# A change to a kernel

A Trainium2 kernel in raw Bass. Each change is traced through the code before it is run; then its result is given, and at the end why.

## The inputs

From the reference program:

~~~python
kernel_name = 'mk_macaron_d4_jaxref_r8_cdd0c4'
~~~

The reference program's inputs, by name, type and shape:

~~~text
L0_attn_x: float32 [16, 256, 128]
L0_attn_wq: float32 [128, 128]
L0_attn_bq: float32 [128]
L0_attn_wk: float32 [128, 128]
L0_attn_bk: float32 [128]
L0_attn_wv: float32 [128, 128]
L0_attn_bv: float32 [128]
L0_attn_wo: float32 [128, 128]
L0_attn_bo: float32 [128]
L0_ffn_router_w: float32 [128, 8]
L0_ffn_router_b: float32 [8]
L0_ffn_w1: float32 [8, 128, 1024]
L0_ffn_b1: float32 [8, 1024]
L0_ffn_w2: float32 [8, 512, 128]
L0_ffn_b2: float32 [8, 128]
L1_attn_Wq: float32 [128, 128]
L1_attn_Wk: float32 [128, 128]
L1_attn_Wv: float32 [128, 128]
L1_attn_Wo: float32 [128, 128]
L1_attn_bo: float32 [128]
L1_ffn_router_w: float32 [64, 128]
L1_ffn_w_gate: float32 [64, 128, 96]
L1_ffn_w_up: float32 [64, 128, 96]
L1_ffn_w_down: float32 [64, 96, 128]
L1_ffn_ws_gate_up: float32 [128, 192]
L1_ffn_ws_down: float32 [96, 128]
L2_attn_W_Q: float32 [128, 1024]
L2_attn_W_K: float32 [128, 1024]
L2_attn_W_V: float32 [128, 1024]
L2_attn_W_fc: float32 [1024, 128]
L2_attn_gamma: float32 [128]
L2_attn_beta: float32 [128]
L2_ffn_Wr: float32 [48, 128]
L2_ffn_W1: float32 [48, 4, 128, 128]
L2_ffn_b1: float32 [48, 4, 128]
L2_ffn_W2: float32 [48, 4, 128, 32]
L2_ffn_b2: float32 [48, 4, 32]
L3_attn_W_q: float32 [128, 128]
L3_attn_W_k: float32 [128, 128]
L3_attn_W_v: float32 [128, 128]
L3_attn_W_o: float32 [128, 128]
L3_ffn_w1_w: float32 [512, 128]
L3_ffn_w1_s: float32 [512]
L3_ffn_w2_w: float32 [512, 128]
L3_ffn_w2_s: float32 [512]
L3_ffn_h1_w: float32 [512, 512]
L3_ffn_h1_s: float32 [512]
L3_ffn_h2_w: float32 [512, 512]
L3_ffn_h2_s: float32 [512]
L3_ffn_w3_w: float32 [128, 512]
L3_ffn_w3_s: float32 [128]
~~~

## The kernel

This version passes the check below. Parts that the changes do not touch are left out, as marked.

~~~python
from contextlib import ExitStack, contextmanager
import concourse.bass as bass
from concourse import mybir
F32 = mybir.dt.float32
BF16 = mybir.dt.bfloat16
U32 = mybir.dt.uint32
ALU = mybir.AluOpType
ACT = mybir.ActivationFunctionType
AX = mybir.AxisListType
P = 128
D = 128
B, N = 16, 256
TOKENS = B * N
TILES = TOKENS // P
CT = 4
CW = CT * P
CHUNKS = TILES // CT
class Signal:
    def __init__(self, sem, ahead):
        self.sem = sem
        self.ahead = ahead
    def past(self, n):
        return n + 1 + self.ahead
class Stage:
# ... lines 25 to 32 left out
    def sig(self, name, ahead=0):
        s = Signal(self.ctx.enter_context(self.nc.semaphore(self.prefix + name)), ahead)
        self.made.append(s)
        return s
# ... lines 37 to 39 left out
    def reset_pool_dmas(self, pool):
        nums = [s.sem.num for s in self.pools]
        pool.dma_reset(range(min(nums), max(nums) + 1))
    def sb(self, name, shape, dt=F32):
        return self.ctx.enter_context(self.nc.sbuf_tensor(self.prefix + name, shape, dt))
    def ps(self, name, shape, dt=F32):
        return self.ctx.enter_context(self.nc.psum_tensor(self.prefix + name, shape, dt))
    def ready(self):
        nums = [s.sem.num for s in self.made]
        self.nc.sync.sem_clear(range(min(nums), max(nums) + 1))
        if self.pools:
            nums = [s.sem.num for s in self.pools]
# ... lines 52 to 62 left out
class Core:
    def __init__(self, nc, ctx, inputs, out):
# ... lines 65 to 67 left out
        def sb(name, shape, dt=F32):
            return ctx.enter_context(nc.sbuf_tensor(name, shape, dt))
# ... lines 70 to 75 left out
        self.ident = sb("ident", [P, P])
# ... lines 77 to 80 left out
        self.xnt = sb("xnt", [P, 2, CW])
        self.all_xn = sb("all_xn", [P, TILES, D])
        self.rows_dram = nc.dram_tensor("rows_dram", (TOKENS, D), F32, kind="Internal").ap()
        self.table_dram = nc.dram_tensor("table_dram", (TOKENS + 64, D + 68), F32, kind="Internal").ap()
        self.acc_dram = nc.dram_tensor("acc_dram", (4 * (TOKENS + 64), D), F32, kind="Internal").ap()
# ... lines 86 to 91 stand in the diff
    s.tp_banks = tp_banks
    s.xn_ready = s.sig("xn_ready")
    s.tp_ready = s.sig("tp_ready", 2)
    s.xnt_ready = s.sig("xnt_ready", 2)
    s.scale_ready = s.sig("scale_ready")
    s.var_ready = s.sig("var_ready")
    s.tp = s.ps("tp", [P, tp_banks, CW])
def ln_scales_dve(dve, core, s, ln_eps=1e-5):
# ... lines 100 to 115 left out
def ln_scales_pool(pool, core, s, chunks=range(CHUNKS)):
# ... lines 117 to 120 left out
def ln_dve(dve, core, s, c, u, copied=None):
# ... lines 122 to 127 left out
        last = dve.tensor_scalar(core.xn[:, u, j, :], core.x[:, bass.ds(t, 1), :],
                                 core.mean[:, bass.ds(t, 1)], core.rstd[:, bass.ds(t, 1)],
                                 ALU.subtract, ALU.mult)
    last.then_inc(s.xn_ready.sem, 1)
def ln_pe(pe, core, s, c, u):
    pe.wait_ge(s.xn_ready.sem, s.xn_ready.past(c))
    pe.wait_ge(s.xnt_ready.sem, s.xnt_ready.past(c - s.tp_banks))
    for j in range(CT):
        last = pe.transpose(s.tp[:, u % s.tp_banks, j * P:(j + 1) * P], core.xn[:, u, j, :], core.ident[:, :])
    last.then_inc(s.tp_ready.sem, 1)
def ln_act(act, core, s, c, u):
    act.wait_ge(s.tp_ready.sem, s.tp_ready.past(c))
    act.activation(core.xnt[:, u, :], s.tp[:, u % s.tp_banks, :], ACT.Copy).then_inc(s.xnt_ready.sem, 1)
def new_sums_dve(dve, core, c, tiles=range(CT)):
    for j in tiles:
        t = c * CT + j
        last = dve.bn_stats(core.sums[:, bass.ds(t, 1), :], core.x[:, bass.ds(t, 1), :])
    return last
def each_pair(eng, first, last, body):
    assert first % 2 == 0 and last % 2 == 0
    with eng.Fori(first // 2, last // 2) as pair:
# ... lines 149 to 156 left out
HEADS = 16
# ... lines 158 to 174 left out
        self.earlier = s.sb("earlier", [P, P])
# ... lines 176 to 179 left out
        self.after = s.sb("after", [P, TILES], BF16)
# ... lines 181 to 183 left out
def l0_ffn(core, held, load):
# ... lines 185 to 190 left out
    with stage(nc) as s:
# ... lines 192 to 271 left out
        y_done = s.sig("y_done")
# ... lines 273 to 348 left out
        def _(dve):
# ... lines 350 to 377 left out
            for c in range(CHUNKS):
# ... lines 379 to 385 left out
                dve.tensor_tensor(rows(logits, c * CT, CT), yp[:, 0:CT * EXPERTS].rearrange("p (t e) -> p t e", e=EXPERTS),
                                  rb[:, :].unsqueeze(1).to_broadcast([P, CT, EXPERTS]), ALU.add).then_inc(logits_kept.sem, 1)
# ... lines 388 to 444 left out
            dve.tensor_tensor(slot_id[:, :, 1, :], slot_hot[:, :, :],
                              held.after[:, :].unsqueeze(2).to_broadcast([P, TILES, SLOTS]), ALU.mult).then_inc(tile_ids.sem, 1)
# ... lines 447 to 478 left out
            def add(i):
                dve.wait_ge(y_done.sem, y_done.past(i))
                xi = xg[:, bass.ds(i, 1), 0:D]
                dve.tensor_tensor(xi, yp[:, 0:P].unsqueeze(1), xi, ALU.add).then_inc(y_taken.sem, 1)
# ... lines 483 to 500 left out
        def _(act):
            for c in range(CHUNKS):
                ln_act(act, core, s, c, c % 2)
            def fill_xs(i, u, half, more):
                act.wait_ge(gathered[u].sem, half * 16 + 16 * (more + 1))
# ... lines 506 to 509 left out
            def keep_xst(i, u):
                act.wait_ge(xt_done.sem, xt_done.past(i))
                act.activation(xst[:, u, :], xt, ACT.Copy).then_inc(xst_kept.sem, 1)
# ... lines 513 to 516 left out
            act.activation(slot_id[:, :, 0, :], slot_hot[:, :, :], ACT.Copy, scale=held.part[:, 0:1]).then_inc(part_ids.sem, 1)
# ... lines 518 to 523 left out
            def body(i, u, before, after, half):
# ... lines 525 to 531 left out
                act.activation(ht[:, u, :, :], htp[:, u, :, :], ACT.Copy, scale=0.5).then_inc(ht_kept.sem, 1)
# ... lines 533 to 542 left out
        def _(pe):
# ... lines 544 to 546 left out
            for c in range(CHUNKS):
                if c + 1 < CHUNKS:
                    ln_pe(pe, core, s, c + 1, 1 - c % 2)
                pe.wait_ge(s.xnt_ready.sem, s.xnt_ready.past(c))
# ... lines 551 to 574 left out
            def turn(i, u):
                pe.wait_ge(xs_ready.sem, xs_ready.past(i))
                pe.wait_ge(xst_kept.sem, xst_kept.past(i - 1))
                pe.transpose(xt, xs[:, u, 0:D], core.ident[:, :]).then_inc(xt_done.sem, 1)
# ... lines 579 to 610 left out
def l0_attn(core):
    nc, w = core.nc, core.w
    NT = N // P
# ... lines 614 to 617 left out
    with stage(nc) as s:
# ... lines 619 to 637 left out
        ot = s.sb("ot", [P, NT, P])
# ... lines 639 to 646 left out
        filled = s.sig("filled")
# ... lines 648 to 651 left out
        xnt_ready = s.sig("xnt_ready")
# ... lines 653 to 659 left out
        o_ready = s.sig("o_ready")
        o_turned = s.sig("o_turned")
        ot_kept = s.sig("ot_kept")
        y_done = s.sig("y_done")
        x_added = s.sig("x_added")
# ... lines 665 to 755 left out
            def add(b):
                xs = rows(core.x, b * NT, NT)
                dve.wait_ge(y_done.sem, y_done.past(b))
                dve.tensor_tensor(xs, xs, back[:, 1, :, :], ALU.add).then_inc(x_added.sem, 1)
                dve.drain()
                for t in range(NT):
                    dve.bn_stats(core.sums[:, bass.ds(b * NT + t, 1), :], core.x[:, bass.ds(b * NT + t, 1), :])
# ... lines 763 to 823 left out
        def _(pe):
# ... lines 825 to 851 left out
            def out_product(b):
                pe.wait_ge(ot_kept.sem, ot_kept.past(b))
                for t in range(NT):
                    pe.matmul(back[:, 1, t, :], ot[:, t, :], wo[:, :], start=True, stop=False)
                    last = pe.matmul(back[:, 1, t, :], ones_b[:, :], bias3[:, 3 * P:4 * P], start=False, stop=True)
                last.then_inc(y_done.sem, 1)
# ... lines 858 to 884 left out
def l1_ffn(core):
    nc, w = core.nc, core.w
    EXPERTS, _, F = w["L1_ffn_w_gate"].shape
    CAP = 64
    PAIRS = EXPERTS // 2
    TOP = 8
    RING = 4
    HALF = TILES // 2
    ROUNDS = CAP // TOP
    GROUP = 4
# ... lines 895 to 899 left out
    with stage(nc) as s:
# ... lines 901 to 937 left out
        both = s.sb("both", [EXPERTS, 2 * CAP])
# ... lines 939 to 955 left out
        tp = s.ps("tp", [P, 2, CW])
# ... lines 957 to 969 left out
        xnt_ready = s.sig("xnt_ready")
# ... lines 971 to 998 left out
        y_done = s.sig("y_done")
# ... lines 1000 to 1097 left out
        def _(dve):
# ... lines 1099 to 1195 left out
            pairs = lambda t: t[:, :].rearrange("p (n u) -> p u n", u=2)
# ... lines 1197 to 1237 left out
        def _(act):
# ... lines 1239 to 1250 left out
            def exp(c):
                act.wait_ge(shifted.sem, shifted.past(c))
                here = table_rows[:, c * CT:(c + 1) * CT, D:D + EXPERTS]
# ... lines 1254 to 1388 left out
def l1_attn(core):
# ... lines 1390 to 1392 left out
    with stage(nc) as s:
# ... lines 1394 to 1398 left out
        kn = s.sb("kn", [P, CT, P])
        qt = s.sb("qt", [P, CT, P])
# ... lines 1401 to 1421 left out
        y_done = s.sig("y_done")
        x_added = s.sig("x_added", 1)
# ... lines 1424 to 1434 left out
        def _(dve):
# ... lines 1436 to 1443 left out
            def invert(c, u):
                dve.wait_ge(exp_done.sem, exp_done.past(2 * c + 1))
                dve.reciprocal(ksum[:, u, :], ksum[:, u, :])
                dve.reciprocal(qsum[:, u, :], qsum[:, u, :])
                dve.drain()
                dve.tensor_scalar(ksum[:, u, :], ksum[:, u, :], CTX_SCALE, None, ALU.mult)
# ... lines 1450 to 1512 left out
        def _(pe):
# ... lines 1514 to 1533 left out
            def body(c, u, ahead=2):
# ... lines 1535 to 1562 left out
                last.then_inc(y_done.sem, 1)
# ... lines 1564 to 1568 left out
def l2_ffn(core, held=None):
    nc, w = core.nc, core.w
    EXPERTS, S, _, _ = w["L2_ffn_W1"].shape
    K = D // S
    CAP = int(1.5 * TOKENS / EXPERTS)
# ... lines 1574 to 1576 left out
    LANES = 32
# ... lines 1578 to 1585 left out
    with stage(nc) as s:
# ... lines 1587 to 1608 left out
        before = s.sb("before", [P, CAP // 2])
# ... lines 1610 to 1636 left out
        tp = s.ps("tp", [P, 2, CW])
# ... lines 1638 to 1644 left out
        filled = s.sig("filled")
# ... lines 1646 to 1651 left out
        xnt_ready = s.sig("xnt_ready")
# ... lines 1653 to 1671 left out
        y_done = s.sig("y_done")
# ... lines 1673 to 1684 left out
        def _(sp):
# ... lines 1686 to 1692 left out
            sp.wait_ge(filled.sem, 1)
# ... lines 1694 to 1711 left out
            def move(g):
                sp.wait_ge(best_found.sem, best_found.past(g))
                sp.dma_start(other[0:LANES, :, :], lists[LANES:2 * LANES, :, :]).then_inc(moved.sem, 16)
                sp.dma_start(other[2 * LANES:3 * LANES, :, :], lists[3 * LANES:P, :, :]).then_inc(moved.sem, 16)
            def move2(g):
                sp.wait_ge(sorted_ready.sem, sorted_ready.past(g))
                sp.dma_start(other2[:, :, :], merge[2 * LANES:3 * LANES, 1, :, :]).then_inc(moved2.sem, 16)
            move(0)
            move2(0)
            for n in range(EXPERTS - RING):
                sp.wait_ge(y_done.sem, y_done.past(n))
# ... lines 1723 to 1734 left out
        def _(pool):
            ln_scales_pool(pool, core, s, range(2))
            pool.memset(zero[:, :, :], 0.0).then_inc(filled.sem, 1)
# ... lines 1738 to 1744 left out
            def gather(n):
                if n in (0, LANES):
                    pool.wait_ge(index_ready.sem, index_ready.past(n // LANES))
# ... lines 1748 to 1768 left out
        def _(dve):
# ... lines 1770 to 1815 left out
            def sort_step(j):
                n = 3 * LANES
                far = CAP // 2 >> j
                def half(buf, field, side):
# ... lines 1820 to 1861 left out
            def place(g):
                dve.wait_ge(slots_turned.sem, slots_turned.past(g))
                first, count = GROUPS[g]
                here = slice(first, first + count)
# ... lines 1866 to 1902 left out
            for q in range(4):
                dve.wait_ge(acc_loaded[q].sem, 32)
                c8 = slice(q * 8, (q + 1) * 8)
# ... lines 1906 to 1910 left out
        def _(act):
            act.wait_ge(wr_turned.sem, 1)
            act.activation(wr[:, 0:EXPERTS], lp[:, 0, 0:EXPERTS], ACT.Copy)
            act.activation(wr[:, EXPERTS:2 * LANES], lp[:, 0, 0:2 * LANES - EXPERTS], ACT.Copy)
            act.activation(b1[:, :, :], lp[:, 1, 0:S * EXPERTS].rearrange("p (j e) -> p j e", e=EXPERTS), ACT.Copy).then_inc(wr_kept.sem, 1)
            def keep_logits(i):
                act.wait_ge(routed.sem, routed.past((i // 2 + 1) * CHUNKS - 2 + i % 2))
                act.activation(lt[:, i // 2, i % 2, :], lp[:, i, :], ACT.Copy).then_inc(logits_kept.sem, 1)
            for c in range(CHUNKS):
                act.wait_ge(tp_ready.sem, tp_ready.past(c))
                act.activation(xnt[:, c, :], tp[:, c % 2, :], ACT.Copy).then_inc(xnt_ready.sem, 1)
            for i in range(4):
                keep_logits(i)
            if held:
                for (m, ob, _, _), loaded in zip(held.mats, raw_loaded):
                    act.wait_ge(loaded.sem, 32)
                    for o in range(ob):
                        last = act.activation(raw[m][:, o, :], raw[m][:, o, :], ACT.Copy, scale=scl[m][:, o:o + 1])
                    last.then_inc(raw_scaled.sem, 1)
                n = 0
                for m, ob, width, half in held.mats:
                    for o in range(ob if width > P else 1):
                        act.wait_ge(raw_turned.sem, raw_turned.past(n))
                        to = held.wt[m][:, 0, :].rearrange("p (q i) -> p q i", q=4) if width == P else held.wt[m][:, :, o * P:(o + 1) * P]
                        act.activation(to, hu[:, n % 2, :].rearrange("p (q i) -> p q i", q=4), ACT.Copy, scale=half).then_inc(wt_kept.sem, 1)
# ... lines 1936 to 1939 left out
            def turn(n):
# ... lines 1941 to 1943 left out
                act.activation(xgt[:, n % 2, :], tp[:, 0, 0:P], ACT.Copy).then_inc(xt_kept.sem, 1)
            def gelu(n):
                u = n % 2
                act.wait_ge(h_done.sem, h_done.past(n))
                if n >= 2:
                    act.wait_ge(y_done.sem, y_done.past(n - 2))
# ... lines 1950 to 1952 left out
            def keep(n):
                u = n % 2
                if n in (0, LANES):
                    act.wait_ge(index_ready.sem, index_ready.past(n // LANES))
                act.wait_ge(y_done.sem, y_done.past(n))
                if n >= RING:
                    act.wait_ge(added[u].sem, 16 * ((n - RING) // 2 + 1))
                act.activation(yo[:, n % RING, :].rearrange("p (j c) -> p j c", j=S),
                               lp[:, u, :].rearrange("p (j c) -> p j c", j=S)[:, :, 0:K], ACT.Copy,
# ... lines 1962 to 1974 left out
        def _(pe):
            pe.wait_ge(w_loaded.sem, 32)
            pe.transpose(lp[:, 0, 0:EXPERTS], wr_raw[:, :], core.ident[0:EXPERTS, 0:EXPERTS])
            for j in range(S):
                last = pe.transpose(lp[:, 1, j * EXPERTS:(j + 1) * EXPERTS], b1_raw[:, j * P:(j + 1) * P], core.ident[0:EXPERTS, 0:EXPERTS])
            last.then_inc(wr_turned.sem, 1)
            def turn_x(c):
                pe.wait_ge(xn_ready.sem, xn_ready.past(c))
                if c >= 2:
                    pe.wait_ge(xnt_ready.sem, xnt_ready.past(c - 2))
                for j in range(CT):
                    last = pe.transpose(tp[:, c % 2, j * P:(j + 1) * P], core.all_xn[:, c * CT + j, :], core.ident[:, :])
                last.then_inc(tp_ready.sem, 1)
            def route(g, c):
                lanes = slice(c // 2 * LANES, (c // 2 + 1) * LANES)
                pe.matmul(lp[lanes, 2 * g + c % 2, :], wr[:, g * LANES:(g + 1) * LANES], xnt[:, c, :],
# ... lines 1991 to 1993 left out
            for c in range(CHUNKS):
                if c + 1 < CHUNKS:
                    turn_x(c + 1)
                pe.wait_ge(xnt_ready.sem, xnt_ready.past(c))
# ... lines 1998 to 2000 left out
            def turn_slots(g):
                pe.wait_ge(listed.sem, listed.past(g))
                for a in range(2):
                    last = pe.transpose(slots(g)[:, a, :], final[:, a, :], core.ident[0:LANES, 0:LANES])
                last.then_inc(slots_turned.sem, 1)
            if held:
                n = 0
                for k, (m, ob, width, _) in enumerate(held.mats):
                    pe.wait_ge(raw_scaled.sem, raw_scaled.past(k))
                    for o in range(ob if width > P else 1):
                        pe.wait_ge(wt_kept.sem, wt_kept.past(n - 2))
                        for q in range(4):
                            block_of = raw[m][:, q, :] if width == P else raw[m][:, o, q * P:(q + 1) * P]
                            last = pe.transpose(hu[:, n % 2, q * P:(q + 1) * P], block_of, core.ident[:, :])
# ... lines 2015 to 2022 left out
            def turn(n):
# ... lines 2024 to 2026 left out
                pe.transpose(tp[:, 0, 0:P], xg[:, n % RING, :], core.ident[:, :]).then_inc(xt_done.sem, 1)
# ... lines 2028 to 2036 left out
            def down(n):
# ... lines 2038 to 2044 left out
                pe.matmul(lp[:, u, :].rearrange("p (j c) -> p j c", j=S)[:, :, 0:K], ones_b[:, :],
                          b2[:, n, :].rearrange("p (j c) -> p j c", j=S), start=False, stop=True).then_inc(y_done.sem, 1)
# ... lines 2047 to 2057 left out
def l2_attn(core):
    nc, w = core.nc, core.w
    HV = 64
    PAIRS = w["L2_attn_W_Q"].shape[1] // P
    HALVES = PAIRS * P // CW
    PH = CW // P
# ... lines 2064 to 2069 stand in the diff
        wk = s.sb("wk", [P, PAIRS * P])
        wv = s.sb("wv", [P, PAIRS * P])
        wfc = s.sb("wfc", [P, PAIRS, P])
        gamma = s.sb("gamma", [P, P])
        beta = s.sb("beta", [P, P])
# ... lines 2075 to 2083 stand in the diff
        rm = s.sb("rm", [P, NT, 2])
        rv = s.sb("rv", [P, NT])
        rd = s.sb("rd", [P, NT])
        power = s.sb("power", [P, NT])
        pj = s.ps("pj", [P, 2, CW])
        kn = s.ps("kn", [P, 4, CW])
        y = s.ps("y", [P, 2, NT, P])
        w_loaded = s.sig("w_loaded")
        vectors_loaded = s.sig("vectors_loaded")
        filled = s.sig("filled")
        projected = s.sig("projected")
# ... lines 2095 to 2105 stand in the diff
        rd_ready = s.sig("rd_ready")
        s.ready()
        block = s.ctx.enter_context(nc.Block())
        @block.sync
        def _(sp):
            for t, m in ((wq, "W_Q"), (wk, "W_K"), (wv, "W_V")):
                sp.dma_start(t[:, :], w[f"L2_attn_{m}"]).then_inc(w_loaded.sem, 16)
# ... lines 2113 to 2122 stand in the diff
                pool.wait_ge(rv_ready.sem, rv_ready.past(b))
# ... lines 2124 to 2141 stand in the diff
                    dve.tensor_scalar(r[:, i, t, :], core.x[:, bass.ds(j, 1), :], core.mean[:, bass.ds(j, 1)],
                                      core.rstd[:, bass.ds(j, 1)], ALU.subtract, ALU.mult)
                dve.drain()
                dve.wait_ge(y_done.sem, y_done.past(n))
                dve.tensor_tensor(r[:, i, :, :], r[:, i, :, :], y[:, i, :, :], ALU.add).then_inc(x_added.sem, 1)
                dve.drain()
                for t in range(NT):
                    dve.bn_stats(rs[:, t, :], r[:, i, t, :])
                dve.drain()
                for t in range(NT):
                    dve.bn_aggr(rm[:, t, :], rs[:, t, :])
                dve.drain()
                dve.tensor_scalar(rv[:, :], rm[:, :, 1], 1e-5, None, ALU.add).then_inc(rv_ready.sem, 1)
                dve.wait_ge(rd_ready.sem, rd_ready.past(n))
                for t in range(NT):
                    dve.tensor_scalar(r[:, i, t, :], r[:, i, t, :], rm[:, t, 0:1], rd[:, t:t + 1], ALU.subtract, ALU.mult)
                dve.drain()
                for v, op in ((gamma, ALU.mult), (beta, ALU.add)):
                    dve.tensor_tensor(r[:, i, :, :], r[:, i, :, :], v[:, :].unsqueeze(1).to_broadcast([P, NT, P]), op)
                    dve.drain()
                xs = rows(core.x, n * NT, NT)
                dve.tensor_tensor(xs, xs, r[:, i, :, :], ALU.add)
                dve.drain()
                for t in range(NT):
                    dve.bn_stats(core.sums[:, bass.ds(n * NT + t, 1), :], core.x[:, bass.ds(n * NT + t, 1), :])
# ... lines 2167 to 2218 stand in the diff
                if 0 in pairs:
                    pe.wait_ge(s.xnt_ready.sem, s.xnt_ready.past(c))
                for p in pairs:
                    if p == 1:
                        pe.wait_ge(v_kept.sem, v_kept.past(8 * c - 1))
                    else:
# ... lines 2225 to 2247 stand in the diff
                            pe.wait_ge(v_kept.sem, v_kept.past(8 * c + 4 * i + n - 1))
# ... lines 2249 to 2255 stand in the diff
                        for a in range(2):
                            h = 2 * p + a
# ... lines 2258 to 2286 stand in the diff
            pe.wait_ge(filled.sem, filled.past(0))
# ... lines 2288 to 2319 stand in the diff
        self.HB = self.HID // P
        HB, HID = self.HB, self.HID
        self.mats = [("w1", HB, P, 1.0), ("w2", HB, P, 1.0), ("h1", HB, HID, 1.0), ("h2", HB, HID, 1.0),
                     ("w3", 1, HID, 0.5)]
# ... lines 2324 to 2328 left out
def l3_ffn(core, held, first):
# ... lines 2330 to 2332 left out
    HALF = HB // 2
    LAYERS = ("h1", "h2")
    READS = 7
    with stage(nc) as s:
# ... lines 2337 to 2365 left out
        y_done = s.sig("y_done")
        x_added = s.sig("x_added", 2)
# ... lines 2368 to 2370 left out
        def bank(n):
# ... lines 2372 to 2377 left out
        def _(dve):
# ... lines 2379 to 2390 left out
            def layer(c, k, src):
                b11, b12, b21, b22 = (quad(src, i, n) for i in range(2) for n in range(2))
# ... lines 2393 to 2408 left out
                dve.tensor_tensor(c11[:, :, :], p1[:, :, :], bank(1), ALU.add).then_inc(taken.sem, 1)
                dve.wait_ge(product_done.sem, product_done.past(at + 2))
                dve.tensor_tensor(u2[:, :, :], p1[:, :, :], bank(4), ALU.add).then_inc(taken.sem, 1)
                dve.drain()
                dve.wait_ge(product_done.sem, product_done.past(at + 3))
                dve.tensor_tensor(u3[:, :, :], u2[:, :, :], bank(2), ALU.add).then_inc(taken.sem, 1)
                dve.drain()
                dve.wait_ge(product_done.sem, product_done.past(at + 4))
                dve.tensor_tensor(c22[:, :, :], u3[:, :, :], bank(3), ALU.add).then_inc(taken.sem, 1)
                dve.tensor_tensor(u4[:, :, :], u2[:, :, :], bank(3), ALU.add).then_inc(taken.sem, 1)
                dve.wait_ge(product_done.sem, product_done.past(at + 5))
                dve.tensor_tensor(c21[:, :, :], u3[:, :, :], bank(0), ALU.add).then_inc(taken.sem, 1)
                dve.drain()
                dve.wait_ge(product_done.sem, product_done.past(at + 6))
                dve.tensor_tensor(c12[:, :, :], u4[:, :, :], bank(1), ALU.add).then_inc(taken.sem, 1)
            def body(c, u, more=True):
# ... lines 2425 to 2433 left out
                dve.wait_ge(y_done.sem, y_done.past(c))
                xs = rows(core.x, c * CT, CT)
                dve.tensor_tensor(xs, xs, y[:, u, :, :], ALU.add).then_inc(x_added.sem, 1)
                dve.wait_ge(x_added.sem, x_added.past(c))
# ... lines 2438 to 2442 left out
        def _(act):
            ln_act(act, core, s, 0, 0)
            def body(c, u, more=True):
# ... lines 2446 to 2448 left out
                if more:
                    ln_act(act, core, s, c + 1, 1 - u)
                for k, h in ((0, hb), (1, hc)):
                    act.wait_ge(product_done.sem, product_done.past(14 * c + 7 * k))
                    act.activation(p1[:, :, :], bank(0), ACT.Copy).then_inc(p1_kept.sem, 1)
# ... lines 2454 to 2460 left out
        def _(pe):
            ln_pe(pe, core, s, 0, 0)
            def product(weights, src, n):
                for o in range(HALF):
                    for f in range(HALF):
                        last = pe.matmul(bank(n)[:, o, :], weights[:, f, o * P:(o + 1) * P], src[:, f, :],
                                         start=f == 0, stop=f == HALF - 1)
                last.then_inc(product_done.sem, 1)
            def layer(c, k, src):
                m = LAYERS[k]
                b11, b12, b21, b22 = (quad(src, i, n) for i in range(2) for n in range(2))
                s1, s2, s3, s4 = (mix[m][:, n, :, :] for n in range(4))
                before, now, gelu, ready = 2 * READS * c + READS * (k - 1), 2 * READS * c + READS * k, 8 * c, 8 * c + 4 * k
# ... lines 2474 to 2476 left out
                else:
                    pe.wait_ge(gelu_done.sem, gelu_done.past(gelu))
                    pe.wait_ge(taken.sem, taken.past(before + 5))
# ... lines 2480 to 2482 left out
                else:
                    pe.wait_ge(gelu_done.sem, gelu_done.past(gelu + 2))
                    pe.wait_ge(taken.sem, taken.past(before + 6))
# ... lines 2486 to 2499 left out
            def body(c, u, more=True):
                pe.wait_ge(s.xnt_ready.sem, s.xnt_ready.past(c))
# ... lines 2502 to 2514 left out
                pe.wait_ge(x_added.sem, x_added.past(c - 2))
# ... lines 2516 to 2523 left out
                last.then_inc(y_done.sem, 1)
# ... lines 2525 to 2527 left out
def l3_attn(core):
    nc, w = core.nc, core.w
    NT = N // P
# ... lines 2531 to 2538 left out
    HALF = HEADS // 2
# ... lines 2540 to 2543 left out
    with stage(nc) as s:
# ... lines 2545 to 2563 left out
        den = s.sb("den", [P, NT, HEADS])
        o = s.sb("o", [P, NT, P])
        ot = s.sb("ot", [P, NT, P])
# ... lines 2567 to 2598 left out
        o_turned = s.sig("o_turned", 2)
        o_ready = s.sig("o_ready")
        o_turned2 = s.sig("o_turned2")
        ot_kept = s.sig("ot_kept")
        y_done = s.sig("y_done")
        x_added = s.sig("x_added", 2)
# ... lines 2605 to 2610 left out
        def _(sp):
# ... lines 2612 to 2623 left out
            def load(c, u, i, free=True):
# ... lines 2625 to 2629 left out
                sp.dma_start(kx[0:ROWS, slot, :, :].rearrange("r h t -> r (h t)"),
                             k_dram[slot].rearrange("a d h t -> (a d) (h t)").unsqueeze(1).to_broadcast([TERMS * DH, TERMS, HEADS * N])).then_inc(kq_loaded[slot].sem, 16)
# ... lines 2632 to 2640 left out
            sp.dma_start(kx[ROWS:ALL_ROWS, :, :, :].rearrange("p u h t -> p (u h t)").rearrange("p (n t) -> p n t", t=CW),
                         ones[:, :].unsqueeze(1).to_broadcast([TERMS, SLOTS * HEADS * N // CW, CW])).then_inc(ones_loaded.sem, 16)
# ... lines 2643 to 2682 left out
        def _(dve):
# ... lines 2684 to 2698 left out
            def largest(b, i, n):
                t, pairs = n // HALF, n % HALF
                dve.wait_ge(sa_done.sem, sa_done.past(STEPS * b + n))
                dve.tensor_reduce(mx[:, i, t, 2 * pairs:2 * pairs + 2], sa[:, n % 2, :, :], AX.X, ALU.max).then_inc(max_done.sem, 1)
# ... lines 2703 to 2712 left out
            def normalise(b, t):
                dve.wait_ge(o_turned.sem, o_turned.past(NT * b + t))
                dve.reciprocal(den[:, t, :], mt[:, :, DH])
                dve.drain()
                dve.tensor_tensor(o[:, t, :].rearrange("p (h e) -> p h e", h=HEADS), mt[:, :, 0:DH],
                                  den[:, t, :].unsqueeze(2).to_broadcast([P, HEADS, DH]), ALU.mult).then_inc(o_ready.sem, 1)
            def add(b):
                xs = rows(core.x, b * NT, NT)
                dve.wait_ge(y_done.sem, y_done.past(b))
                dve.tensor_tensor(xs, xs, mb[:, 1, :].rearrange("p (t e) -> p t e", t=NT), ALU.add).then_inc(x_added.sem, 1)
                dve.drain()
                for t in range(NT):
                    dve.bn_stats(core.sums[:, bass.ds(b * NT + t, 1), :], core.x[:, bass.ds(b * NT + t, 1), :])
            dve.memset(ones[:, :], 1.0).then_inc(ones_ready.sem, 1)
            dve.memset(m3[:, :, :, TERMS:, :], 0.0)
            dve.tensor_copy(ident_b[:, :], core.ident[:, :]).then_inc(ident_ready.sem, 1)
# ... lines 2729 to 2742 left out
            def body(c, u, before, after):
                for i in range(2):
                    b = 2 * c + i
                    prev, more = i or before, i == 0 or after
# ... lines 2747 to 2766 left out
        def _(act):
            def keep(c, n):
                act.wait_ge(projected.sem, projected.past(2 * c + n))
                act.wait_ge(split_done.sem, split_done.past(2 * c + n - 2))
                act.activation(proj[:, n, :], pj[:, :], ACT.Copy, scale=1.0 / DH ** 0.5 if n else 1.0).then_inc(pj_kept.sem, 1)
# ... lines 2772 to 2775 left out
            def keep_nm(b, i):
                act.wait_ge(nm_turned.sem, nm_turned.past(b))
                act.activation(nm[:, i, :], nm_ps[:, :], ACT.Copy).then_inc(nm_kept.sem, 1)
            def keep_ob(b, half):
                act.wait_ge(av_done.sem, av_done.past(BURSTS * b + (half + 1) * (BURSTS // 2) - 1))
                act.wait_ge(o_turned.sem, o_turned.past(NT * b - 1))
                act.activation(oc[:, half, :], ob[:, half, :], ACT.Copy).then_inc(ob_kept.sem, 1)
            def keep_ot(b):
                act.wait_ge(o_turned2.sem, o_turned2.past(b))
                act.activation(ot[:, :, :], mb[:, 0, :].rearrange("p (t e) -> p t e", t=NT), ACT.Copy).then_inc(ot_kept.sem, 1)
# ... lines 2786 to 2797 left out
            def body(c, u, before, after):
                for i in range(2):
                    b = 2 * c + i
                    prev, more = i or before, i == 0 or after
# ... lines 2802 to 2822 left out
        def _(pe):
# ... lines 2824 to 2831 left out
            def row_scores(b, slot, n):
                t, pairs = n // HALF, n % HALF
# ... lines 2834 to 2852 left out
            def values(b, u, i, m):
                quad, k = m // 2, m % 2
                half, cols = quad // 2, slice(quad % 2 * N, (quad % 2 + 1) * N)
# ... lines 2856 to 2876 left out
            def out_product(b):
                pe.wait_ge(ot_kept.sem, ot_kept.past(b))
                for t in range(NT):
                    last = pe.matmul(mb[:, 1, t * P:(t + 1) * P], ot[:, t, :], wt["W_o"][:, :], start=True, stop=True)
                last.then_inc(y_done.sem, 1)
# ... lines 2882 to 2909 left out
            def body(c, u, before, after):
                for i in range(2):
                    b = 2 * c + i
                    slot, other = 2 * u + i, 2 * (1 - u) + i
                    prev, more = i or before, i == 0 or after
# ... lines 2915 to 2968 left out
            last_b = 2 * CHUNKS - 1
# ... lines 2970 to 3015 left out
        core = Core(nc, ctx, inputs, out)
# ... lines 3017 to 3047 left out
~~~

## The check

Each version is built for the chip and then run in the instruction-level simulator with its race detector on. The run must end, and the outputs must be finite and agree with the reference within bounds. A version can fail by a data race, a semaphore race, a deadlock, NaN or inf, wrong values, a read of memory that it has not written, or a refusal by the build. The simulator fills memory that was never written with NaN and refuses most reads of bytes that still belong to an earlier tile. The race detector takes semaphore waits and drains, with what follows from them, as order. Queue order serves between TensorE's matmuls and transposes, except in the row-tile case below; on another engine it does not order a compute instruction's write after an earlier compute instruction's read, whatever the distance. It also counts as data races, when nothing orders them, two engines on one PSUM bank and 32-partition quadrant, reads included; two matmuls from different row tiles of one tiling mode into one bank and quadrant; and two Pool instructions in which different Q7 cores both read or both write the same 16 partitions, the cores being counted from each operand's start partition. A wait on an engine's compute instruction covers its earlier compute instructions. Most reads of SBUF or PSUM bytes last written under another tensor's name are refused, padding included.

## Change 1, to the kernel above

~~~diff
--- before.py
+++ after.py
@@ -86,6 +86,7 @@
         self.k_dram = nc.dram_tensor("k_dram", (4, 3, D // 16, 16, N), BF16, kind="Internal").ap()
         self.q_dram = nc.dram_tensor("q_dram", (4, D // 16, 3, 16, N), BF16, kind="Internal").ap()
         self.parts_dram = nc.dram_tensor("parts_dram", (2, 2, 3, D, CW), BF16, kind="Internal").ap()
+        self.share_dram = nc.dram_tensor("share_dram", (8, CW), F32, kind="Internal").ap()
         self.x_dram = nc.dram_tensor("x_dram", (TOKENS + 1, D + 8), F32, kind="Internal").ap()
         self.y_dram = nc.dram_tensor("y_dram", (TOKENS + 1 + (TILES + 7) * P, D + 8), F32, kind="Internal").ap()
 def ln_signals(s, tp_banks=2):
@@ -2064,6 +2065,8 @@
     NT = N // P
     GROUP = PAIRS // 2
     HW1 = HV + 1
+    LANES = 32
+    COLS = P // LANES
     with stage(nc) as s:
         ln_signals(s, 1)
         wq = s.sb("wq", [P, PAIRS * P])
@@ -2075,9 +2078,11 @@
         qt = s.sb("qt", [P, 2, PAIRS, CW])
         ks = s.sb("ks", [P, NT, PAIRS * P])
         vs = s.sb("vs", [P, NT, 2 * PAIRS, HW1])
-        kvs = s.sb("kvs", [P, PAIRS, HW1])
-        den = s.sb("den", [P, 2, 2, GROUP])
-        o = s.sb("o", [P, NT, PAIRS, P])
+        kvs = s.sb("kvs", [P, PAIRS, P])
+        kss = s.sb("kss", [P, PAIRS, LANES])
+        den = s.sb("den", [P, CW])
+        share = s.sb("share", [P, PAIRS, N])
+        num = s.sb("num", [P, PAIRS, N])
         ot = s.sb("ot", [P, PAIRS, N])
         r = s.sb("r", [P, 2, NT, P])
         rs = s.sb("rs", [P, NT, 6])
@@ -2095,11 +2100,16 @@
         act_kept = s.sig("act_kept", 1)
         v_kept = s.sig("v_kept", 1)
         kv_done = s.sig("kv_done")
-        kvs_ready = s.sig("kvs_ready", 2)
-        nd_done = s.sig("nd_done")
-        o_turned = s.sig("o_turned")
-        ot_kept = s.sig("ot_kept", 1)
-        o_ready = s.sig("o_ready", 2)
+        kvs_ready = s.sig("kvs_ready")
+        kss_ready = s.sig("kss_ready")
+        den_done = s.sig("den_done")
+        den_kept = s.sig("den_kept", 1)
+        den_inverted = s.sig("den_inverted")
+        share_stored = s.sig("share_stored")
+        share_loaded = s.sig("share_loaded")
+        num_done = s.sig("num_done")
+        num_kept = s.sig("num_kept", 4)
+        ot_ready = s.sig("ot_ready")
         y_done = s.sig("y_done")
         x_added = s.sig("x_added", 1)
         rv_ready = s.sig("rv_ready")
@@ -2113,10 +2123,19 @@
             sp.dma_start(wfc[:, :, :], w["L2_attn_W_fc"].rearrange("(a p) n -> p a n", p=P)).then_inc(w_loaded.sem, 16)
             for t, m in ((gamma, "gamma"), (beta, "beta")):
                 sp.dma_start(t[:, :], w[f"L2_attn_{m}"].partition_broadcast(P)).then_inc(vectors_loaded.sem, 16)
+            with sp.Fori(0, B) as b:
+                sp.wait_ge(den_inverted.sem, den_inverted.past(b))
+                sp.dma_start(core.share_dram, den[0:P:LANES // 2, :]).then_inc(share_stored.sem, 16)
+                sp.wait_ge(share_stored.sem, b * 16 + 16)
+                for a in range(2):
+                    sp.dma_start(share[a * HV:(a + 1) * HV, :, :].rearrange("p (j q) n -> p j (q n)", j=COLS),
+                                 core.share_dram.rearrange("(j a) m -> a j m", a=2)[a].unsqueeze(0).to_broadcast([HV, COLS, CW])).then_inc(share_loaded.sem, 16)
         @block.gpsimd
         def _(pool):
             ln_scales_pool(pool, core, s)
             pool.memset(vs[:, :, :, HV:HW1], 1.0).then_inc(filled.sem, 1)
+            pool.memset(kss[:, :, :], 0.0).then_inc(filled.sem, 1)
+            pool.memset(kvs[:, :, :], 0.0).then_inc(filled.sem, 1)
             pool.memset(power[:, :], -0.5)
             pool.drain()
             with pool.Fori(0, B) as b:
@@ -2124,18 +2143,25 @@
                 pool.tensor_tensor(rd[:, :], rv[:, :], power[:, :], ALU.pow).then_inc(rd_ready.sem, 1)
         @block.vector
         def _(dve):
-            def divide(c, i, m):
-                g, t = m // NT, m % NT
-                bank = 2 - m % 2 * 2
-                dve.wait_ge(nd_done.sem, nd_done.past(4 * (2 * c + i) + m))
-                src = kn[:, bank:bank + 2, 0:GROUP * HW1].rearrange("p a (n v) -> p a n v", v=HW1)
-                dve.tensor_scalar(den[:, m % 2, :, :], src[:, :, :, HV], 1e-8, None, ALU.add)
-                dve.drain()
-                dve.reciprocal(den[:, m % 2, :, :], den[:, m % 2, :, :])
-                dve.drain()
-                dve.tensor_tensor(o[:, t, g * GROUP:(g + 1) * GROUP, :].rearrange("p n (a v) -> p a n v", a=2),
-                                  src[:, :, :, 0:HV],
-                                  den[:, m % 2, :, :].unsqueeze(3).to_broadcast([P, 2, GROUP, HV]), ALU.mult).then_inc(o_ready.sem, 1)
+            def sum_keys(b):
+                for g in range(2):
+                    dve.wait_ge(kv_done.sem, kv_done.past(2 * b + g))
+                    for a in range(2):
+                        rows_a = slice(a * HV, (a + 1) * HV)
+                        last = dve.tensor_copy(kss[rows_a, g * GROUP:(g + 1) * GROUP, a * LANES // 2],
+                                               kn[rows_a, g, 0:GROUP * HW1].rearrange("p (n v) -> p n v", v=HW1)[:, :, HV])
+                last.then_inc(kss_ready.sem, 1)
+            def invert(b):
+                dve.wait_ge(den_done.sem, den_done.past(b))
+                dve.tensor_scalar(den[:, :], s.tp[:, 0, :], 1e-8, None, ALU.add).then_inc(den_kept.sem, 1)
+                dve.drain()
+                dve.reciprocal(den[:, :], den[:, :]).then_inc(den_inverted.sem, 1)
+            def divide(b):
+                dve.wait_ge(share_loaded.sem, b * 32 + 32)
+                for h in range(2):
+                    here = slice(h * GROUP, (h + 1) * GROUP)
+                    dve.wait_ge(num_kept.sem, num_kept.past(4 * b + 2 * h + 1))
+                    dve.tensor_tensor(ot[:, here, :], num[:, here, :], share[:, here, :], ALU.mult).then_inc(ot_ready.sem, 1)
             def add(n, i):
                 for t in range(NT):
                     j = n * NT + t
@@ -2167,52 +2193,61 @@
             ln_scales_dve(dve, core, s)
             ln_dve(dve, core, s, 0, 0)
             dve.wait_ge(vectors_loaded.sem, 32)
+            dve.wait_ge(filled.sem, filled.past(2))
             def body(c, u, before, after):
                 for i in range(2):
-                    for m in range(4):
-                        divide(c, i, m)
+                    b = 2 * c + i
+                    sum_keys(b)
+                    invert(b)
                     if i == 0 and after:
                         ln_dve(dve, core, s, c + 1, 1 - u)
                     if i or before:
-                        add(2 * c + i - 1, 1 - i)
+                        add(b - 1, 1 - i)
+                    divide(b)
             each_chunk(dve, body)
             add(2 * CHUNKS - 1, 1)
         @block.scalar
         def _(act):
-            def keep_q(c, u):
-                for p in range(PAIRS):
+            def keep_q(c, u, pairs=range(PAIRS)):
+                for p in pairs:
                     act.wait_ge(projected.sem, projected.past(24 * c + p))
                     act.activation(qt[:, u, p, :], pj[:, p % 2, :], ACT.Sigmoid).then_inc(act_kept.sem, 1)
             def keep_kv(c, i, g):
                 act.wait_ge(kv_done.sem, kv_done.past(4 * c + 2 * i + g))
-                act.activation(kvs[:, g * GROUP:(g + 1) * GROUP, :],
-                               kn[:, g, 0:GROUP * HW1].rearrange("p (n v) -> p n v", v=HW1), ACT.Copy).then_inc(kvs_ready.sem, 1)
+                for a in range(2):
+                    rows_a = slice(a * HV, (a + 1) * HV)
+                    last = act.activation(kvs[rows_a, g * GROUP:(g + 1) * GROUP, rows_a],
+                                          kn[rows_a, g, 0:GROUP * HW1].rearrange("p (n v) -> p n v", v=HW1)[:, :, 0:HV], ACT.Copy)
+                last.then_inc(kvs_ready.sem, 1)
+            def keep_num(b, half):
+                for k in range(2):
+                    m = 2 * half + k
+                    act.wait_ge(num_done.sem, num_done.past(4 * b + m))
+                    act.activation(num[:, 2 * m:2 * m + 2, :], kn[:, (2 + m) % 4, :].rearrange("p (a n) -> p a n", a=2),
+                                   ACT.Copy).then_inc(num_kept.sem, 1)
             ln_act(act, core, s, 0, 0)
             keep_q(0, 0)
+            act.wait_ge(filled.sem, filled.past(2))
             def body(c, u, before, after):
                 for i in range(2):
+                    b = 2 * c + i
                     for t in range(NT):
                         for h in range(HALVES):
                             n = t * HALVES + h
                             act.wait_ge(projected.sem, projected.past(24 * c + 8 + 8 * i + 2 * n))
                             act.activation(ks[:, t, h * CW:(h + 1) * CW], pj[:, 0, :], ACT.Sigmoid).then_inc(act_kept.sem, 1)
-                            if i or before:
-                                act.wait_ge(o_turned.sem, o_turned.past(4 * (2 * c + i - 1) + n))
-                                act.activation(ot[:, h * PH:(h + 1) * PH, t * P:(t + 1) * P],
-                                               s.tp[:, 0, :].rearrange("p (a n) -> p a n", n=P), ACT.Copy).then_inc(ot_kept.sem, 1)
                             act.wait_ge(projected.sem, projected.past(24 * c + 8 + 8 * i + 2 * n + 1))
                             act.activation(vs[:, t, 2 * h * PH:2 * (h + 1) * PH, 0:HV],
                                            pj[:, 1, :].rearrange("p (a v) -> p a v", v=HV), ACT.Copy).then_inc(v_kept.sem, 1)
                     for g in range(2):
                         keep_kv(c, i, g)
-                if after:
-                    ln_act(act, core, s, c + 1, 1 - u)
-                    keep_q(c + 1, 1 - u)
+                    if i and after:
+                        ln_act(act, core, s, c + 1, 1 - u)
+                    for half in range(2):
+                        keep_num(b, half)
+                        if i and after:
+                            keep_q(c + 1, 1 - u, range(4 * half, 4 * half + 4))
             each_chunk(act, body)
-            for n in range(4):
-                act.wait_ge(o_turned.sem, o_turned.past(4 * (2 * CHUNKS - 1) + n))
-                act.activation(ot[:, n % HALVES * PH:(n % HALVES + 1) * PH, n // HALVES * P:(n // HALVES + 1) * P],
-                               s.tp[:, 0, :].rearrange("p (a n) -> p a n", n=P), ACT.Copy).then_inc(ot_kept.sem, 1)
         @block.tensor
         def _(pe):
             def q_groups(c, u, pairs=range(PAIRS)):
@@ -2225,23 +2260,13 @@
                         pe.wait_ge(act_kept.sem, act_kept.past(16 * c + max(p - 2, -1)))
                     pe.matmul(pj[:, p % 2, :], wq[:, p * P:(p + 1) * P], core.xnt[:, u, :],
                               start=True, stop=True).then_inc(projected.sem, 1)
-            def turn_quad(b, n):
-                t, h = n // HALVES, n % HALVES
-                if n == 0:
-                    pe.wait_ge(o_ready.sem, o_ready.past(4 * b + 3))
-                pe.wait_ge(ot_kept.sem, ot_kept.past(4 * b + n - 1))
-                for a in range(PH):
-                    last = pe.transpose(s.tp[:, 0, a * P:(a + 1) * P], o[:, t, h * PH + a, :], core.ident[:, :])
-                last.then_inc(o_turned.sem, 1)
-            def kv_groups(c, u, i, prev):
+            def kv_groups(c, u, i):
                 for t in range(NT):
                     x_tile = core.xnt[:, u, (i * NT + t) * P:(i * NT + t + 1) * P]
                     for h in range(HALVES):
                         n = t * HALVES + h
                         pe.wait_ge(act_kept.sem, act_kept.past(16 * c + 8 + 4 * i + n - 1 - (i == 0 and n == 0)))
                         pe.matmul(pj[:, 0, :], x_tile, wk[:, h * CW:(h + 1) * CW], start=True, stop=True).then_inc(projected.sem, 1)
-                        if prev:
-                            turn_quad(2 * c + i - 1, n)
                         if i == 0 and n == 0:
                             pe.wait_ge(act_kept.sem, act_kept.past(16 * c + 7))
                         else:
@@ -2249,7 +2274,7 @@
                         pe.matmul(pj[:, 1, :], x_tile, wv[:, h * CW:(h + 1) * CW], start=True, stop=True).then_inc(projected.sem, 1)
             def kv_products(c, i, g):
                 if g == 0:
-                    pe.wait_ge(o_ready.sem, o_ready.past(4 * (2 * c + i) - 1))
+                    pe.wait_ge(num_kept.sem, num_kept.past(4 * (2 * c + i) - 1))
                 for n in range(GROUP):
                     p = g * GROUP + n
                     for t in range(NT):
@@ -2258,29 +2283,38 @@
                             last = pe.matmul(kn[a * HV:(a + 1) * HV, g, n * HW1:(n + 1) * HW1],
                                              ks[:, t, h * HV:(h + 1) * HV], vs[:, t, h, :], start=t == 0, stop=t == NT - 1)
                 last.then_inc(kv_done.sem, 1)
-            def q_products(c, u, i, m):
-                g, t = m // NT, m % NT
-                bank = 2 - m % 2 * 2
+            def denominators(c, u, i, ln):
                 b = 2 * c + i
-                pe.wait_ge(kvs_ready.sem, kvs_ready.past(2 * b + (0 if m == 0 else 1)))
-                if m != 1:
-                    pe.wait_ge(o_ready.sem, o_ready.past(4 * b + m - 2))
-                for n in range(GROUP):
-                    p = g * GROUP + n
+                pe.wait_ge(kss_ready.sem, kss_ready.past(b))
+                if ln:
+                    pe.wait_ge(s.xnt_ready.sem, s.xnt_ready.past(c + 1))
+                pe.wait_ge(den_kept.sem, den_kept.past(b - 1))
+                for q in range(2):
+                    for j in range(COLS):
+                        last = pe.matmul(s.tp[j * LANES:(j + 1) * LANES, 0, q * N:(q + 1) * N], kss[:, 2 * j + q, :],
+                                         qt[:, u, 2 * j + q, i * N:(i + 1) * N], start=True, stop=True)
+                last.then_inc(den_done.sem, 1)
+            def numerators(c, u, i, half):
+                b = 2 * c + i
+                pe.wait_ge(kvs_ready.sem, kvs_ready.past(2 * b + half))
+                if half == 0:
+                    pe.wait_ge(num_kept.sem, num_kept.past(4 * b - 3))
+                for k in range(2):
+                    m = 2 * half + k
                     for a in range(2):
-                        rows_a = slice(a * HV, (a + 1) * HV)
-                        last = pe.matmul(kn[:, bank + a, n * HW1:(n + 1) * HW1], qt[rows_a, u, p, i * N + t * P:i * N + (t + 1) * P],
-                                         kvs[rows_a, p, :], start=True, stop=True)
-                last.then_inc(nd_done.sem, 1)
-            def out_product(b, i, t, pairs=range(PAIRS)):
-                if t == 0:
-                    pe.wait_ge(ot_kept.sem, ot_kept.past(4 * b + 3))
-                    pe.wait_ge(x_added.sem, x_added.past(b - 1))
-                for p in pairs:
-                    last = pe.matmul(y[:, i, t, :], ot[:, p, t * P:(t + 1) * P], wfc[:, p, :],
-                                     start=p == 0, stop=p == PAIRS - 1)
-                if t == NT - 1 and PAIRS - 1 in pairs:
-                    last.then_inc(y_done.sem, 1)
+                        p = 2 * m + a
+                        last = pe.matmul(kn[:, (2 + m) % 4, a * N:(a + 1) * N], kvs[:, p, :], qt[:, u, p, i * N:(i + 1) * N],
+                                         start=True, stop=True)
+                    last.then_inc(num_done.sem, 1)
+            def out_product(b, i):
+                pe.wait_ge(x_added.sem, x_added.past(b - 1))
+                for t in range(NT):
+                    for p in range(PAIRS):
+                        if t == 0 and p % GROUP == 0:
+                            pe.wait_ge(ot_ready.sem, ot_ready.past(2 * b + p // GROUP))
+                        last = pe.matmul(y[:, i, t, :], ot[:, p, t * P:(t + 1) * P], wfc[:, p, :],
+                                         start=p == 0, stop=p == PAIRS - 1)
+                last.then_inc(y_done.sem, 1)
             ln_pe(pe, core, s, 0, 0)
             pe.wait_ge(w_loaded.sem, 64)
             q_groups(0, 0)
@@ -2288,32 +2322,23 @@
             def body(c, u, before, after):
                 for i in range(2):
                     b = 2 * c + i
-                    prev = i or before
-                    kv_groups(c, u, i, prev)
-                    if prev:
-                        out_product(b - 1, 1 - i, 0)
+                    kv_groups(c, u, i)
                     pe.wait_ge(act_kept.sem, act_kept.past(16 * c + 11 + 4 * i))
                     pe.wait_ge(v_kept.sem, v_kept.past(8 * c + 3 + 4 * i))
                     for g in range(2):
                         kv_products(c, i, g)
                     if i and after:
+                        pe.wait_ge(den_kept.sem, den_kept.past(b - 1))
                         ln_pe(pe, core, s, c + 1, 1 - u)
-                    for m in range(2):
-                        q_products(c, u, i, m)
-                    if prev:
-                        out_product(b - 1, 1 - i, 1)
-                    if i and after:
-                        q_groups(c + 1, 1 - u, range(0, 4))
-                    for m in range(2, 4):
-                        q_products(c, u, i, m)
-                    if i and after:
-                        q_groups(c + 1, 1 - u, range(4, 8))
+                    if i or before:
+                        out_product(b - 1, 1 - i)
+                    denominators(c, u, i, i and after)
+                    for half in range(2):
+                        numerators(c, u, i, half)
+                        if i and after:
+                            q_groups(c + 1, 1 - u, range(4 * half, 4 * half + 4))
             each_chunk(pe, body)
-            last_b = 2 * CHUNKS - 1
-            for n in range(4):
-                turn_quad(last_b, n)
-            for t in range(NT):
-                out_product(last_b, 1, t)
+            out_product(2 * CHUNKS - 1, 1)
 class L3Weights:
     def __init__(self, s):
         self.HID = 512
~~~

### Trace

1. The diff, in order:
   - Core: adds `share_dram`, (8, 512) F32, internal.
   - l2_attn constants: LANES 32, COLS 4.
   - Buffers: `kvs` grows to [P, 8, 128]. `kss`, `share` and `num` are new, `den` becomes [P, 512], and `o` goes.
   - Signals: `nd_done`, `o_turned`, `ot_kept` and `o_ready` go. `kvs_ready` loses its ahead of 2, and kss/den/share/num/ot signals are added.
   - SP: a loop over b stores `den` rows and loads `share`.
   - Pool: memsets of `kss` and `kvs`.
   - DVE: `sum_keys`, `invert` and a new `divide`.
   - ACT: `keep_kv` is split in two diagonal halves, `keep_num` is new, and `ot` copies are removed.
   - PE: `turn_quad` goes. `denominators` writes `s.tp`, `numerators` writes `kn` banks (2+m)%4, and `out_product` waits on `ot_ready`.

2. Initialisation. Does anything read unwritten bytes of `kss` or `kvs`? Pool zeroes both whole. DVE and ACT each do `wait_ge(filled.sem, filled.past(2))`, value 3, which the third memset supplies. Their diagonal writes come after it, and PE waits on `kss_ready` or `kvs_ready`, so all 32 `kss` columns and 128 `kvs` columns are written. `den` gets all 128 partitions from `s.tp`, since j = 0..3 gives 32 partitions each and q = 0, 1 gives 256 columns each. This closes.

3. Indices. In `kss`, half a holds the key sum in column 16a. The matmul for pair 2j+q therefore puts head a's denominator at partition 32j+16a, columns q*256 onward. `den[0:P:LANES // 2, :]` takes partitions 0, 16, ..., 112, eight rows, row 2j+a. The load takes rows with `(j a)` into `(j q)` pairs, so pair 2j+q receives its own row half. The values agree. The matmul output starts at 0/32/64/96 with 32 columns of weights, all legal positions, and its 256 columns stay in one bank. The DMA steps partitions in dim 0 only.

4. DMA reuse of `share`, `den` and `share_dram`. Can store b+1 overtake load b? SP waits `den_inverted.past(b+1)`. That increment is on DVE behind `divide(b)`, which waited `share_loaded` at b*32+32. For b=0 that is 32, both loads complete; for b=7, 256; for b=15, 512. The same chain protects `den` from `invert(b+1)` during its store. The load waits `share_stored` at b*16+16, the full increment, as the Trainium skill's DMA page requires for a DMA reading what another wrote. Closed.

5. `num` banks. m=0..3 go to banks 2, 3, 0, 1. For b=0, `num_kept.past(-1)` is 4 and is met by the ahead. For b=1 the value is 8, so all four copies of b=0 are done before `kv_products` rewrites banks 0 and 1. Numerators of half 1 write banks 0 and 1 after `kvs_ready.past(2b+1)` (ACT reads finished) and after `denominators` waited `kss_ready.past(b)` (DVE reads finished). PE against each reader is ordered.

6. Now the two readers of `kn` banks 0 and 1 against one another. DVE: `dve.wait_ge(kv_done.sem, kv_done.past(2 * b + g))`, then `tensor_copy` from `kn[rows_a, g, 0:GROUP * HW1]`, column HV. ACT: `act.wait_ge(kv_done.sem, kv_done.past(4 * c + 2 * i + g))`, then `activation` from `kn[rows_a, g, 0:GROUP * HW1]`, columns 0:HV. At c=0, i=0, g=0 both wait for `kv_done` >= 1 and both read bank 0 of `kn`, partitions 0:64, then 64:128. Does anything put one behind the other?
   - ACT's `keep_kv` has no wait on `kss_ready`. Its earlier waits in the body are on `projected`, which PE raises.
   - DVE's `sum_keys` has no wait on `kvs_ready`.
   - `kss_ready` and `kvs_ready` are both waited on by PE only, in `denominators` and `numerators`, after both reads.
   - The columns differ, but the bank and quadrants are the same.

   The Trainium skill's PSUM page says that a ScalarE read with a VectorE read on one bank and quadrant collides, even at disjoint columns, and corrupts the readers. The check counts reads as well. So the pair is unordered: a bank conflict.

7. Does it hold on other trips? For g=1 at b=0 both wait for 2 and read bank 1. At b=7 the waits are 15 and 16 on both engines. At b=15 they are 31 and 32. DVE's `add(b - 1, ...)` or `divide(b-1)` before `sum_keys(b)` orders earlier work only. Every trip has the pair released by one PE increment.

8. `s.tp`. Could `ln_pe` overwrite it before DVE reads it? Before `ln_pe`, PE waits `den_kept.past(b - 1)`. After it, `denominators` waits `xnt_ready.past(c + 1)` when ln is true, so ACT's copy is finished before the denominators land. DVE reads after `den_done`. Closed, with ACT and DVE kept apart there.

9. Progress. At i=1 with after, `ln_pe` needs `xn_ready` of c+1, given by DVE at i=0 after `invert`. `out_product(b-1)` needs `ot_ready.past(2(b-1)+1)` from `divide(b-1)`, which DVE issues before `sum_keys(b)`. `add(b-1)` waits `y_done` from `out_product(b-1)`, ahead of PE's denominators. `divide(b)` waits `num_kept.past(4b+1)` and `past(4b+3)`, from numerators that need nothing later from DVE. No cycle appears, so the run reaches the racing reads.

10. `ot`. `divide(b)` rewrites it after `num_kept` of b, whose numerators follow `out_product(b-1)` on PE. Ordered. Growth is about 13 KiB and the total cannot be formed from the printed lines; nothing printed points to an overflow.

11. Weighing: the values, DMA chain, progress and initialisation hold. The one fault is step 6, where ACT and DVE read one `kn` bank and the same quadrants after a common `kv_done` wait with no edge between them. It stands from the first batch on every schedule. The forecast is a data race by PSUM bank conflict.

Verdict before the run: it fails with a data race (chance of passing: 4 in 100).

### Result

The version failed with a data race.

~~~text
PsumBankConflict: PSUM bank conflict (core 0): Activation READ(s10_kn) and the earlier DVE READ(s10_kn) both use PSUM bank 3, partitions 0-31, and nothing orders them: the earlier instruction is DVE instruction #2124 and engine Activation is only synchronized with DVE instructions through #2123.
Prior Instruction I-12323 : DVE TensorCopy wait:S[s10_kv_done]>=1 out=[dt.float32@s10_kss_set:[[256, 64], [32, 4]]] in=[dt.float32@s10_kn_set+64:[[2048, 64], [65, 4]]] 
Current Instruction I-13293 : ACT Activation wait:S[s10_kv_done]>=1 out=[dt.float32@s10_kvs_set:[[1024, 64], [128, 4], [1, 64]]] in=[dt.float32@s10_kn_set:[[2048, 64], [65, 4], [1, 64]], 0, 1, 0] func=ActivationFunctionType.Copy 
~~~

## Trying a fix

Step 6 found this fault: the DVE TensorCopy of `sum_keys` and the ACT Activation of `keep_kv` both wait only for `s10_kv_done` >= 1 and read `s10_kn` in PSUM bank 3, partitions 0-31. A repair needs an ACT wait on `kss_ready` before the reads.

~~~diff
--- before.py
+++ after.py
@@ -2240,4 +2240,5 @@
                             act.activation(vs[:, t, 2 * h * PH:2 * (h + 1) * PH, 0:HV],
                                            pj[:, 1, :].rearrange("p (a v) -> p a v", v=HV), ACT.Copy).then_inc(v_kept.sem, 1)
+                    act.wait_ge(kss_ready.sem, kss_ready.past(b))
                     for g in range(2):
                         keep_kv(c, i, g)
~~~

`kss_ready` rises on the last copy of `sum_keys(b)`, so both DVE reads precede both ACT reads on every trip. The next DVE reads wait for a later `kv_done`, which PE raises after ACT's copies. The new wait could close a cycle, but `sum_keys(b)` needs only `divide(b - 1)`, `kv_done` and earlier work that ACT has already served. Counts and space stay unchanged. The remaining risk is a second fault hidden by the first, in left-out lines or in the new DMA chain. Chance of passing: 86 in 100.

The patched version passed the check.

The pass confirms that `kss_ready.past(b)` on ACT closes the reported pair, and no second fault showed; the patched version was not run on a chip. It cures the fault. Since `kss_ready` rises once per batch, ACT's bank-0 reads also wait for DVE's bank-1 copies, which the fault does not require. An increment per `g`, with ACT waiting for `past(2 * b + g)` before each `keep_kv` and PE for `past(2 * b + 1)`, would order bank by bank. The text before the run says that a repair needs the wait on ACT; that is too strict, since DVE could instead wait for `kvs_ready.past(2 * b + g)` before its copies.

## Why change 1 failed

The deciding rule stands in the check and the Trainium skill's PSUM page. That page measures ScalarE and VectorE reads of one bank and quadrant, disjoint columns included, as raising `PSUM_COLLISION` and mostly returning wrong data.

Before the change, one ACT activation took all 65 columns. DVE read `kn` banks 0 and 1 only in `divide`, after `nd_done`, whose matmuls had waited for `kvs_ready`.

A chip would be harmed whenever the reads coincide; not run.

The trace in hindsight. Step 6 decided it. Its bank 0 of `kn` fits the message's physical bank 3, with `pj` taking two banks and `s.tp` one ahead of it. Recounting gives 31 and 32 at b=15, 512 for `share_loaded`, 8 for `num_kept` at b=1, and 13216 bytes of growth, matching the trace. One detail is false: step 7 puts `add(b - 1, ...)` before `sum_keys(b)`, but the DVE body issues it after `sum_keys(b)` and `invert(b)`; only `divide(b-1)` and earlier work precede. The missing edge between the two readers is unaffected. The patched version's pass supports steps 2, 3, 4, 5, 8, 9 and 10 in the simulator: initialisation, indices, DMA chain, progress and space. Step 10 left the space total open because of unprinted lines; both the failing version and the patched version built.

To carry over. When a change moves part of a PSUM evacuation to a second engine, check that a wait orders the two readers per bank and quadrant. Disjoint columns and a shared producer semaphore do not separate ScalarE from VectorE.
